# A change to a kernel

A Trainium2 kernel in raw Bass. Each change is traced through the code before it is run; then its result is given, and at the end why.

## The inputs

From the reference program:

~~~python
kernel_name = 'mk_seq_preln_d1_jaxref_r8_a8c573'
_drawn_inputs = setup_inputs
def setup_inputs(seed: int=0):
    np.random.seed(seed)
    _w = jnp.asarray
    def _L0_attn_setup():
        import jax, jax.numpy as jnp
        import numpy as np
        B, T, E, H = (2, 256, 128, 16)
        D = E // H
        key = jax.random.key(seed)
        k = jax.random.split(key, 6)
        return {'x': jax.random.normal(k[0], (B, T, E), dtype=jnp.float32), 'w_att_val': jax.random.normal(k[1], (H, D, D), dtype=jnp.float32) * (6.0 / D) ** 0.5, 'wv_w': jax.random.normal(k[2], (E, E), dtype=jnp.float32) * E ** (-0.5), 'wv_b': jnp.zeros((E,), dtype=jnp.float32), 'out_w': jax.random.normal(k[3], (E, E), dtype=jnp.float32) * E ** (-0.5), 'out_b': jnp.zeros((E,), dtype=jnp.float32)}
    _L0_attn_in = _L0_attn_setup()
    def _L0_ffn_setup():
        import jax, jax.numpy as jnp
        import numpy as np
        B, T, C, E, K, CAP, H = (8, 256, 128, 8, 2, 512, 512)
        key = jax.random.key(seed)
        ks = jax.random.split(key, 6)
        s = 0.02
        return {'x': jax.random.normal(ks[0], (B, T, C), jnp.float32), 'rw1': s * jax.random.normal(ks[1], (C, H), jnp.float32), 'rb1': jnp.zeros((H,), jnp.float32), 'rw2': s * jax.random.normal(ks[2], (H, E), jnp.float32), 'rb2': jnp.zeros((E,), jnp.float32), 'ew1': s * jax.random.normal(ks[3], (E, C, H), jnp.float32), 'eb1': jnp.zeros((E, H), jnp.float32), 'ew2': s * jax.random.normal(ks[4], (E, H, C), jnp.float32), 'eb2': jnp.zeros((E, C), jnp.float32)}
    _L0_ffn_in = _L0_ffn_setup()
    _d = {'L0_attn_x': _L0_attn_in['x'], 'L0_attn_w_att_val': _L0_attn_in['w_att_val'], 'L0_attn_wv_w': _L0_attn_in['wv_w'], 'L0_attn_wv_b': _L0_attn_in['wv_b'], 'L0_attn_out_w': _L0_attn_in['out_w'], 'L0_attn_out_b': _L0_attn_in['out_b'], 'L0_ffn_rw1': _L0_ffn_in['rw1'], 'L0_ffn_rb1': _L0_ffn_in['rb1'], 'L0_ffn_rw2': _L0_ffn_in['rw2'], 'L0_ffn_rb2': _L0_ffn_in['rb2'], 'L0_ffn_ew1': _L0_ffn_in['ew1'], 'L0_ffn_eb1': _L0_ffn_in['eb1'], 'L0_ffn_ew2': _L0_ffn_in['ew2'], 'L0_ffn_eb2': _L0_ffn_in['eb2']}
    _x0 = _d['L0_attn_x']
    _d['L0_attn_x'] = jax.random.normal(jax.random.fold_in(jax.random.key(seed), 1), (8, 512, 128), dtype=_x0.dtype)
    del _x0
    return _d
def setup_inputs(seed=0):
    import zlib
    import numpy as np
    out = dict(_drawn_inputs(seed))
    spreads = {'L0_attn_wv_b': (0.0, 0.1),
     'L0_attn_out_b': (0.0, 0.1),
     'L0_ffn_rb1': (0.0, 0.1),
     'L0_ffn_rb2': (0.0, 0.1),
     'L0_ffn_eb1': (0.0, 0.757),
     'L0_ffn_eb2': (0.0, 0.1)}
    factors = {'L0_ffn_ew1': 2.693}
    for name, (base, spread) in spreads.items():
        noise = np.random.default_rng([zlib.crc32(name.encode()), seed]).standard_normal(out[name].shape)
        drawn = base * np.exp(spread * noise) if base else spread * noise
        out[name] = jnp.asarray(drawn.astype(out[name].dtype))
    for name, factor in factors.items():
        out[name] = (out[name] * factor).astype(out[name].dtype)
    return out
~~~

## The kernel

This version passes the check below. Parts that the changes do not touch are left out, as marked.

~~~python
from contextlib import ExitStack
import concourse.bass as bass
from concourse import mybir
F32 = mybir.dt.float32
BF16 = mybir.dt.bfloat16
I32 = mybir.dt.int32
U32 = mybir.dt.uint32
ALU = mybir.AluOpType
ACT = mybir.ActivationFunctionType
AXIS = mybir.AxisListType
P = 128
NB, T, C = 8, 512, 128
NH, D = 16, 8
TT = T // P
HG = 4
GB = NH // HG
NG = NB * GB
STACK = 64
PARTS = 6
MROW = PARTS * D
NE, CAP, HID = 8, 512, 512
HC = HID // P
NTOK = NB * T
REC = C + 2
SCALE = float(D) ** -0.5
EPS = 1e-5
DROPPED = float(1 << 20)
SLOTS = 8
UNITS = HG * TT
BUSY = (0,)
BANK_PLAIN, BANK_ACC, BANK_SHARED = 3, 5, 6
SHARED = [
    (0, 0, "kT", 2, 0, 0), (0, 2, "qT", 2, 0, 0), (0, 3, "avT", -1, 0, 0), (0, 4, "oT", -1, 1, 0),
    (0, 5, "out", -1, 1, 0), (0, 6, "mT", 1, 0, 0), (0, 7, "zT", 1, 1, 0),
    (1, 0, "kT", 2, 0, 0), (1, 1, "qv", 1, 2, 0), (1, 2, "qT", 2, 0, 0), (1, 3, "avT", -1, 0, 0),
    (1, 4, "qv", 1, 2, 1), (1, 4, "yT", -1, 1, 0), (1, 5, "hid", -1, 4, 0), (1, 6, "mT", 1, 0, 0),
    (1, 7, "hid", -1, 4, 1),
    (2, 0, "kT", 2, 0, 0), (2, 0, "hid", -1, 4, 2), (2, 1, "hid", -1, 4, 3), (2, 2, "qT", 2, 0, 0),
    (2, 3, "avT", -1, 0, 0), (2, 4, "logT", -1, 1, 0), (2, 5, "logit", -1, 1, 0), (2, 6, "mT", 1, 0, 0),
    (3, 0, "kT", 2, 0, 0), (3, 2, "qT", 2, 0, 0), (3, 3, "avT", -1, 0, 0), (3, 4, "rank", -1, 1, 0),
    (3, 6, "mT", 1, 0, 0),
]
USES = ("kT", "qT", "mT", "avT", "oT", "zT", "qv", "out", "yT", "hid", "logT", "logit", "rank")
def live(i, n):
    return not isinstance(i, int) or 0 <= i < n
def need(eng, sem, count):
    if not isinstance(count, int) or count > 0:
        eng.wait_ge(sem, count)
def use_index(b, use):
    g, _, _, off, per, _ = use
    return b + off if per else GB * b + g + off
def use_exists(b, use):
    return live(use_index(b, use), NB if use[4] else NG)
def use_count(b, use):
    i = use_index(b, use)
    return i * use[4] + use[5] + 1 if use[4] else i + 1
def use_before(b, k):
    for back in range(4):
        for n in reversed(range(k if back == 0 else len(SHARED))):
            if use_exists(b - back, SHARED[n]) and use_bank(b - back, n) == use_bank(b, k):
                return SHARED[n][2], use_count(b - back, SHARED[n])
    return None
def use_bank(b, k):
    name, o = SHARED[k][2], SHARED[k][5]
    if isinstance(b, int) and (b, name) == (NB, "hid"):
        return o
    return BANK_SHARED + k % 2
def bank_named(name):
    return use_bank(0, [use[2] for use in SHARED].index(name))
def score_bank(n):
    return 1 if n == GB * UNITS - 1 else n % 3
def scores_before(b, n):
    m = n - 1
    while score_bank(m % (GB * UNITS)) != score_bank(n):
        m -= 1
    return GB * UNITS * b + m + 1
def half(i):
    return i // 2
def run_batches(eng, body):
    body(-1)
    body(0)
    body(1)
    with eng.Fori(2, NB - 2) as b:
        body(b)
    body(NB - 2)
    body(NB - 1)
    body(NB)
def build(nc, x, w_att, wv_w, wv_b, out_w, out_b, rw1, rb1, rw2, rb2, ew1, eb1, ew2, eb2, out):
    rec_d = nc.dram_tensor("dispatched_rows", (NE * CAP, REC), F32).ap()
    y_d = nc.dram_tensor("expert_rows", (2 * NTOK, C), F32).ap()
# ... lines 91 to 94 left out
    with ExitStack() as ctx:
        def sb(name, shape, dt=F32):
            return ctx.enter_context(nc.sbuf_tensor(name, shape, dt))
        def sem(name):
            return ctx.enter_context(nc.semaphore(name))
        ident = sb("ident", [P, P])
        identb = sb("identb", [P, P], BF16)
        before = sb("before", [P, P], BF16)
# ... lines 103 to 132 left out
        ks = [sb(f"ks{i}", [P, HG, T], BF16) for i in range(4)]
        qs = [sb(f"qs{i}", [P, 2, T], BF16) for i in range(2)]
        qm = [sb(f"qm{i}", [P, 2, T], BF16) for i in range(2)]
# ... lines 136 to 161 left out
        over = sb("over", [P, TT, NE])
        addr = sb("addr", [P, 1, TT, NE])
        slot_e = sb("slot_e", [P, 2, TT, NE])
        slot_f = sb("slot_f", [P, 2, TT, 1])
        slot = sb("slot", [P, 2, TT, 1], I32)
        dest = sb("dest", [P, TT, 2])
        blank = sb("blank", [P, 1, TT, REC])
        rec_l = [sb(f"rec_l{i}", [P, TT, REC]) for i in range(2)]
        w1 = [sb(f"w1_{i}", [P, HID]) for i in range(2)]
        w2 = [sb(f"w2_{i}", [P, HC, C]) for i in range(2)]
        b2 = [sb(f"b2_{i}", [P, 1, C]) for i in range(2)]
        meta = [sb(f"meta{i}", [P, TT, 2]) for i in range(2)]
        yb = sb("yb", [P, TT, C])
        xT = [sb(f"xT{i}", [P, CAP]) for i in range(2)]
        hT = [sb(f"hT{i}", [P, HC, CAP]) for i in range(2)]
        y = [sb(f"y{i}", [P, TT, C]) for i in range(2)]
        f_y = [probs[:, i, 0:2, :].rearrange("p k (t c) -> p k t c", t=TT) for i in range(2)]
        f_s = [probs[:, i, 2, :].rearrange("p (t c) -> p t c", t=TT) for i in range(2)]
        f_o = [probs[:, i, 3, :].rearrange("p (t c) -> p t c", t=TT) for i in range(2)]
        ps = ctx.enter_context(nc.psum_tensor("ps", [P, 8, 512], F32))
        plain = [ps[:, BANK_PLAIN + i, :] for i in range(2)]
        acc = ps[:, BANK_ACC, :]
        att_in, raw_in, loaded = sem("att_in"), sem("raw_in"), sem("loaded")
        xa_in, xb_in, x2_out = sem("xa_in"), sem("xb_in"), sem("x2_out")
        blank_out, rec_out = sem("blank_out"), sem("rec_out")
        pool_c, dve_c, act_c, pe_c = sem("pool_c"), sem("dve_c"), sem("act_c"), sem("pe_c")
        pool_waits, dve_waits = sem("pool_waits"), sem("dve_waits")
        kT_done_2 = sem("kT_done_2")
        full = {n: sem(f"{n}_full") for n in USES}
        done = {n: sem(f"{n}_done") for n in USES}
        score_full, exp_done = sem("score_full"), sem("exp_done")
        plain_full, max_done = sem("plain_full"), sem("max_done")
        av_part, av_out = sem("av_part"), sem("av_out")
# ... lines 195 to 203 left out
        def two(name):
            return [sem(f"{name}{r}") for r in range(2)]
        w_in, rl_in, y_out = two("w_in"), two("rl_in"), two("y_out")
        xT_full, xT_done = sem("xT_full"), sem("xT_done")
        h_full, h_act, h_dve = sem("h_full"), sem("h_act"), sem("h_dve")
        y_full, y_bias, y_done, meta_done = sem("y_full"), sem("y_bias"), sem("y_done"), sem("meta_done")
# ... lines 210 to 213 left out
        def _(sp):
# ... lines 215 to 217 left out
            sp.dma_start(w_raw[:, 1, :], out_w).then_inc(raw_in, 16)
            sp.dma_start(b_raw[0:NE * HC, :], eb1.rearrange("e (c p) -> (e c) p", p=P)).then_inc(raw_in, 16)
            sp.dma_start(b_raw[NE * HC:NE * HC + HC, :], rb1.rearrange("(c p) -> c p", p=P)).then_inc(raw_in, 16)
            sp.wait_ge(pool_c, 1)
            sp.dma_start(rw2_s[:, :, 0:NE], rw2.rearrange("(c p) e -> p c e", p=P)).then_inc(loaded, 16)
            def weights_2(e, r):
                sp.dma_start(w2[r][:, :, :], ew2[e].rearrange("(c p) n -> p c n", p=P)).then_inc(w_in[r], 16)
                sp.dma_start(b2[r][:, :, :], eb2[bass.ds(e, 1), :].rearrange("(a b) c -> a b c", a=1)
                             .broadcast_to([P, 1, C])).then_inc(w_in[r], 16)
            def prepare():
                sp.dma_start(rec_d.rearrange("(p e n) r -> p e n r", p=P, n=TT),
                             blank[:, :, :, :].broadcast_to([P, NE, TT, REC])).then_inc(blank_out, 16)
                for k in range(2):
                    for b in range(NB):
                        sp.dma_start(y_v[k, b], blank[:, 0, :, 0:C]).then_inc(blank_out, 16)
                for r in range(2):
                    sp.dma_start(w1[r][:, :], ew1[r]).then_inc(w_in[r], 16)
                    weights_2(r, r)
            def batch(b):
# ... lines 237 to 240 left out
                if live(f, NB):
                    need(sp, z_done, f)
                    sp.dma_start(x_a[:, :, :], x_in[f]).then_inc(xa_in, 16)
                if isinstance(b, int) and b == 0:
                    prepare()
                if live(k, NB):
                    sp.wait_ge(done["out"], k + 1)
                    sp.dma_start(x2_all[:, bass.ds(k, 1), :, :], x2[:, :, :]).then_inc(x2_out, 16)
            run_batches(sp, batch)
            def rows(e, r):
                need(sp, xT_full, e - 1)
                need(sp, meta_done, e - 1)
                sp.dma_start(rec_l[r][:, :, :], rec_v[e]).then_inc(rl_in[r], 16)
            def expert(e, r):
                rows(e, r)
                need(sp, h_full, HC * (e - 1))
                sp.dma_start(w1[r][:, :], ew1[e]).then_inc(w_in[r], 16)
                need(sp, y_bias, e - 1)
                weights_2(e, r)
            sp.wait_ge(rec_out, 16 * 2 * TT * NB)
            rows(0, 0)
            rows(1, 1)
            with sp.Fori(1, NE // 2) as i:
                expert(2 * i, 0)
                expert(2 * i + 1, 1)
            def finish(c, r):
                need(sp, f_sum, c - 1)
                sp.dma_start(f_y[r][:, 0, :, :], y_v[0, c]).then_inc(f_in[r], 16)
                sp.dma_start(f_y[r][:, 1, :, :], y_v[1, c]).then_inc(f_in[r], 16)
            for r in range(2):
                sp.wait_ge(y_out[r], 16 * TT * NE // 2)
            finish(0, 0)
            finish(1, 1)
            with sp.Fori(1, NB // 2) as i:
                finish(2 * i, 0)
                finish(2 * i + 1, 1)
# ... lines 277 to 279 left out
        def _(pe):
# ... lines 281 to 284 left out
            pe.transpose(ps[:, 0, 2 * P:2 * P + NE * HC + HC], b_raw[:, :],
                         ident[0:NE * HC + HC, 0:NE * HC + HC]).then_inc(pe_c, 1)
            pe.wait_ge(act_c, 1)
            pe.wait_ge(pool_c, 2)
            pe.wait_ge(loaded, 16 * 5)
            pe.wait_ge(dve_c, 2)
            def scores(b, G, g, j):
                st, pair = j // 2, j % 2
                if j == 0:
                    need(pe, done["mT"], G + 1)
                for i in range(2):
                    n = UNITS * g + 2 * j + i
                    need(pe, exp_done, scores_before(b, n))
                    pe.matmul(ps[:, score_bank(n), :], ks[g][:, 2 * pair + i, st * P:(st + 1) * P],
                              qm[g % 2][:, pair, :], start=True, stop=True).then_inc(score_full, 1)
            def values(G, g, st):
                if st == 0:
                    need(pe, av_out, G)
                    need(pe, v_done, G + 1)
                need(pe, exp_done, UNITS * G + HG * (st + 1))
                for h in range(HG):
                    mm = pe.matmul(acc[32 * h:32 * h + 32, :], va[g][:, st, h, :], probs[:, st, h, :],
                                   start=(st == 0), stop=(st == TT - 1))
                mm.then_inc(av_part, 1)
            def plain_scores(X, gx, u):
                tt, h = u // HG, u % HG
                if u == 0:
                    need(pe, done["kT"], X + 1)
                    need(pe, kT_done_2, X + 1)
                    need(pe, done["qT"], X + 1)
                need(pe, max_done, TT * HG * X + u - 1)
                pe.matmul(plain[u % 2], qs[gx % 2][:, h // 2, tt * P:(tt + 1) * P],
                          ks[gx % 4][:, h, :], start=True, stop=True).then_inc(plain_full, 1)
            def stack_transposes(shared, src):
                for pair in range(2):
                    for tt in range(TT):
                        n = pair * TT + tt
                        mm = pe.transpose(shared.bitcast(BF16)[:, n * P:(n + 1) * P],
                                          src[:, tt, 2 * pair:2 * pair + 2, :].rearrange("p h c -> p (h c)"),
                                          identb[:, :])
                return mm
            def token_transposes(shared, tile):
                for tt in range(TT):
                    mm = pe.transpose(shared[:, tt * P:(tt + 1) * P], tile(tt), ident[:, :])
                return mm
            def shared_use(b, k):
# ... lines 331 to 384 left out
                elif name == "rank":
                    need(pe, mask_done, i + 1)
                    for n, w in enumerate((before, onesb)):
                        for tt in range(TT):
                            mm = pe.matmul(shared[:, n * NE:(n + 1) * NE], w[:, :], mask[:, tt, :],
                                           start=(tt == 0), stop=(tt == TT - 1))
                mm.then_inc(full[name], 1)
            def batch(b):
                for g in range(GB):
                    G = GB * b + g
                    for j in range(SLOTS):
                        if live(G, NG):
                            scores(b, G, g, j)
                        X, gx = (G + 1, g + 1) if j < 4 else (G + 2, g + 2)
                        uses = [k for k, use in enumerate(SHARED) if use[0:2] == (g, j) and use_exists(b, use)]
                        if live(X, NG):
                            plain_scores(X, gx, (2 * j + 8) % 16)
                        if j == 1 and live(G - 1, NG):
                            values(G - 1, (g - 1) % 4, 3)
                        elif j % 2 and j > 1 and live(G, NG):
                            values(G, g, (j - 3) // 2)
                        elif j % 2 == 0:
                            for k in uses:
                                shared_use(b, k)
                        if live(X, NG):
                            plain_scores(X, gx, (2 * j + 8) % 16 + 1)
                        if j % 2:
                            for k in uses:
                                shared_use(b, k)
            run_batches(pe, batch)
            def rows_T(e, r):
                pe.wait_ge(rl_in[r], 16 * (half(e) + 1))
                need(pe, xT_done, e - 1)
                for n in range(TT):
                    mm = pe.transpose(ps[:, r, n * P:(n + 1) * P], rec_l[r][:, n, 0:C], ident[:, :])
                mm.then_inc(xT_full, 1)
            def first(e, r):
                pe.wait_ge(w_in[r], 48 * (half(e) + 1))
                pe.wait_ge(xT_done, e + 1)
                for c in range(HC):
                    need(pe, h_act if c < 2 else h_dve, 2 * (e - 1) + c % 2 + 1)
                    pe.matmul(ps[:, 2 + c, :], w1[r][:, c * P:(c + 1) * P], xT[r][:, :],
                              start=True, stop=True).then_inc(h_full, 1)
            def second(e, r):
                pe.wait_ge(h_act, 2 * (e + 1))
                pe.wait_ge(h_dve, 2 * (e + 1))
                need(pe, y_bias, e - 1)
                for n in range(TT):
                    o = ps[:, 6 + r, n * C:(n + 1) * C]
                    for c in range(HC):
                        mm = pe.matmul(o, hT[r][:, c, n * P:(n + 1) * P], w2[r][:, c, :],
                                       start=(c == 0), stop=(c == HC - 1))
                mm.then_inc(y_full, 1)
            pe.wait_ge(exp_done, UNITS * NG)
            pe.wait_ge(max_done, TT * HG * NG)
            pe.wait_ge(av_out, NG)
            pe.wait_ge(done["rank"], NB)
            rows_T(0, 0)
            first(0, 0)
            rows_T(1, 1)
            second(0, 0)
            first(1, 1)
            with pe.Fori(1, NE // 2) as i:
                for r in range(2):
                    rows_T(2 * i + r, r)
                    second(2 * i + r - 1, 1 - r)
                    first(2 * i + r, r)
            second(NE - 1, 1)
        @block.scalar
        def _(act):
            def load(dst, src):
                act.dma_start(dst, src).then_inc(loaded, 16)
            load(bv_row[:, :], wv_b.rearrange("(a c) -> a c", a=1).broadcast_to([P, C]))
            load(bo_row[:, :], out_b.rearrange("(a c) -> a c", a=1).broadcast_to([P, C]))
            load(rw1_s[:, :], rw1)
            load(rb2_row[:, :], rb2.rearrange("(a c) -> a c", a=1).broadcast_to([P, NE]))
            act.wait_ge(pool_c, 1)
            act.activation(identb[:, :], ident[:, :], ACT.Copy)
            act.wait_ge(pe_c, 1)
            act.activation(w_qv[:, 1, :], ps[:, 0, 0:P], ACT.Copy)
            act.activation(w_out[:, :], ps[:, 0, P:2 * P], ACT.Copy)
            act.activation(b_hid[:, :], ps[:, 0, 2 * P:2 * P + NE * HC + HC], ACT.Copy).then_inc(act_c, 1)
            act.wait_ge(act_c, 1)
            act.wait_ge(dve_c, 2)
            def exps(G, g, j):
                st, pair = j // 2, j % 2
                need(act, av_part, TT * (G - 1) + st + 1)
                for i in range(2):
                    act.wait_ge(score_full, UNITS * G + 2 * j + i + 1)
                    act.activation(probs[:, st, 2 * pair + i, :], ps[:, score_bank(UNITS * g + 2 * j + i), :],
                                   ACT.Exp, scale=SCALE).then_inc(exp_done, 1)
            def read_out(b, k):
                use = SHARED[k]
                g, _, name, off, _, o = use
                i = use_index(b, use)
                dst, func, bias = None, ACT.Copy, 0.0
                src = ps[:, use_bank(b, k), :]
                if name == "kT":
                    dst = ks[(g + off) % 4][0:STACK, 0:HG:2, :]
                    src = src.bitcast(BF16)[0:STACK, :].rearrange("p (a t) -> p a t", a=2)
                    need(act, score_full, UNITS * (i - 3))
                    if g in BUSY:
                        act.wait_ge(full[name], i + 1)
                        act.activation(ks[(g + off) % 4][STACK:P, 1:HG:2, :],
                                       ps[STACK:P, use_bank(b, k), :].bitcast(BF16)
                                       .rearrange("p (a t) -> p a t", a=2), ACT.Copy).then_inc(kT_done_2, 1)
                elif name == "qT":
                    dst, src = qs[(g + off) % 2][:, :, :].rearrange("p a t -> p (a t)"), src.bitcast(BF16)
                    need(act, plain_full, TT * HG * (i - 1))
                elif name == "oT":
                    dst = oT[:, :]
                    need(act, full["out"], i)
                elif name == "zT":
                    dst = zT[:, :]
                    need(act, full["qv"], 2 * i)
                elif name == "yT":
                    dst = yT[:, :]
                    need(act, full["hid"], HC * i)
                elif name == "qv":
                    dst = qv[:, 2 * o:2 * o + 2, :, :].rearrange("p t a c -> p (t a c)")
                    need(act, split_done, GB * i)
                    need(act, v_done, GB * i)
                elif name == "hid":
                    dst, func, bias = hid[:, o, :], ACT.Relu, b_hid[:, NE * HC + o:NE * HC + o + 1]
                    need(act, full["logT"], i)
                elif name == "logT":
                    dst = logT[:, :]
                    need(act, full["logit"], i)
                else:
                    return
                act.wait_ge(full[name], use_count(b, use))
                act.activation(dst, src, func, bias=bias).then_inc(done[name], 1)
            def batch(b):
                for g in range(GB):
                    G = GB * b + g
                    for j in range(SLOTS):
                        if live(G, NG):
                            exps(G, g, j)
                        if j == 1 and live(G - 1, NG):
                            act.wait_ge(av_part, TT * G)
                            need(act, full["avT"], G - 1)
                            act.activation(av[:, :], acc, ACT.Copy).then_inc(av_out, 1)
                        for k, use in enumerate(SHARED):
                            if use[0:2] == (g, j) and use_exists(b, use):
                                read_out(b, k)
                        if (g, j) == (3, 2) and live(b - 1, NB):
                            act.wait_ge(gap_done, b)
                            act.activation(e_gap[:, :], gap[:, :], ACT.Exp).then_inc(egap_done, 1)
            run_batches(act, batch)
            def expert(e, r):
                act.wait_ge(xT_full, e + 1)
                act.activation(xT[r][:, :], ps[:, r, :], ACT.Copy).then_inc(xT_done, 1)
                need(act, y_full, e - 1)
                for c in range(2):
                    act.wait_ge(h_full, HC * e + c + 1)
                    act.activation(hT[r][:, c, :], ps[:, 2 + c, :], ACT.Relu,
                                   bias=b_hid[:, bass.ds(HC * e + c, 1)]).then_inc(h_act, 1)
            expert(0, 0)
            expert(1, 1)
            with act.Fori(1, NE // 2) as i:
                expert(2 * i, 0)
                expert(2 * i + 1, 1)
            def store(c, r):
                act.wait_ge(f_done, c + 1)
                act.dma_start(out_v[c], f_o[r][:, :, :]).then_inc(done_out[r], 16)
            with act.Fori(0, NB // 2) as i:
                store(2 * i, 0)
                store(2 * i + 1, 1)
        @block.vector
        def _(v):
            v.memset(taken[:, :], 0.0)
            for i in range(4):
                v.memset(qa[i][:, :, :, MROW:STACK], 0.0)
                v.memset(ka[i][:, :, :, MROW + 2:STACK], 0.0)
                ins = v.memset(ka[i][:, :, :, MROW:MROW + 2], 1.0)
            ins.then_inc(dve_c, 1)
            def fill_keys_and_values():
                for i in range(4):
                    v.memset(ks[i][:, :, :], 0.0)
                    v.memset(va[i][:, :, :, D + 1:32], 0.0)
                    ins = v.memset(va[i][:, :, :, D:D + 1], 1.0)
                ins.then_inc(dve_c, 1)
            def statistics(part, src, stat, mv, q, i, ready):
                if part < 2:
                    for tt in (2 * part, 2 * part + 1):
                        v.bn_stats(stat[:, tt, :], src[:, tt, :]).then_inc(q, 1)
                    return
                for tt in range(TT):
                    v.wait_ge(q, TT * i + tt + 1)
                    if not isinstance(i, int):
                        v.sem_inc(dve_waits, 1)
                    a = v.bn_aggr(mv[:, tt, :], stat[:, tt, :])
                a.then_inc(ready, 1)
            def read_out(b, k):
                use = SHARED[k]
                g, _, name, off, _, _ = use
                i = use_index(b, use)
                shared = ps[:, use_bank(b, k), :]
                shared_b = shared.bitcast(BF16)
                if name == "kT" and g not in BUSY:
                    need(v, score_full, UNITS * (i - 3))
                    v.wait_ge(full["kT"], i + 1)
                    v.tensor_copy(ks[(g + off) % 4][STACK:P, 1:HG:2, :],
                                  shared_b[STACK:P, :].rearrange("p (a t) -> p a t", a=2)).then_inc(kT_done_2, 1)
                elif name == "mT":
                    need(v, score_full, UNITS * (i - 1))
                    v.wait_ge(full["mT"], i + 1)
                    v.tensor_copy(qm[(g + off) % 2][:, :, :].rearrange("p a t -> p (a t)"), shared_b)\
                     .then_inc(done["mT"], 1)
                elif name == "avT":
                    t4 = shared.rearrange("p (t h c) -> p t h c", t=TT, h=HG)
                    v.wait_ge(full["avT"], i + 1)
                    v.reciprocal(inv_sum[:, :, :, :], t4[:, :, :, D:D + 1]).then_inc(inv_q, 1)
                    v.wait_ge(inv_q, i + 1)
                    if (g + off) % GB == 0:
                        need(v, full["oT"], b + (g + off) // GB)
                    h0 = HG * ((g + off) % GB)
                    v.tensor_tensor(o_tok[:, :, h0:h0 + HG, :], t4[:, :, :, 0:D],
                                    inv_sum[:, :, :, :].broadcast_to([P, TT, HG, D]), ALU.mult)\
                     .then_inc(done["avT"], 1)
                elif name == "out":
                    v.wait_ge(xbo_done, i + 1)
                    need(v, x2_out, 16 * i)
                    need(v, y_norm, i)
                    v.wait_ge(full["out"], i + 1)
                    v.tensor_tensor(x2[:, :, :].rearrange("p t c -> p (t c)"), shared,
                                    x_bo[:, :, :].rearrange("p t c -> p (t c)"), ALU.add)\
                     .then_inc(done["out"], 1)
            CHAIN = 24
            def route(i, h):
                n = CHAIN * i + (0, 0, 0, 1, 2, 3, 4, 5, 6, 7, 8, 9, 10, 11, 11, 12, 13, 15, 17, 19, 21, 23)[h]
                def step(ins):
                    nonlocal n
                    n += 1
                    ins.then_inc(route_q, 1)
                def last():
                    v.wait_ge(route_q, n)
                def largest(k):
                    step(v.tensor_reduce(top[:, k, :, :], logits[:, :, :], AXIS.X, ALU.max))
                def at_largest(k):
                    step(v.tensor_tensor(tmp[:, :, :], logits[:, :, :], top[:, k, :, :].broadcast_to([P, TT, NE]),
                                         ALU.is_equal))
                def numbered(k):
                    step(v.tensor_tensor(tmp[:, :, :], tmp[:, :, :], falling[:, :, :].broadcast_to([P, TT, NE]),
                                         ALU.mult))
                def first_place(k):
                    step(v.tensor_reduce(pick[:, k, :, :], tmp[:, :, :], AXIS.X, ALU.max))
                def one_hot(k):
                    step(v.tensor_tensor(chosen[:, k, :, :], falling[:, :, :].broadcast_to([P, TT, NE]),
                                         pick[:, k, :, :].broadcast_to([P, TT, NE]), ALU.is_equal))
                if h == 1:
                    v.wait_ge(pool_c, 3)
                    v.wait_ge(full["logit"], i + 1)
                    need(v, egap_done, i)
                    v.tensor_tensor(logits[:, :, :],
                                    ps[:, bank_named("logit"), 0:TT * NE].rearrange("p (t e) -> p t e", t=TT),
                                    rb2_row[:, :].rearrange("p (a e) -> p a e", a=1).broadcast_to([P, TT, NE]),
                                    ALU.add).then_inc(done["logit"], 1)
                elif h == 2:
                    v.wait_ge(done["logit"], i + 1)
                    largest(0)
                elif h in (3, 9):
# ... lines 647 to 678 left out
                elif h == 16:
# ... lines 680 to 682 left out
                    step(v.tensor_tensor(rec[:, :, 1, C], e_gap[:, :], den[:, :], ALU.mult))
                    v.wait_ge(full["rank"], i + 1)
                    v.tensor_tensor(pos[:, 0, :], ps[:, bank_named("rank"), 0:NE], taken[:, :], ALU.add)
                    v.tensor_tensor(taken[:, :], ps[:, bank_named("rank"), NE:2 * NE], taken[:, :], ALU.add)\
                     .then_inc(done["rank"], 1)
                elif h == 17:
                    v.wait_ge(done["rank"], i + 1)
                    step(v.tensor_tensor(pos[:, 1, :], pos[:, 0, :], mask[:, 0, :], ALU.add))
                    last()
# ... lines 692 to 712 left out
            def maximum(X, gx, u):
                if u == 0:
                    need(v, m_done, X - 1)
                v.wait_ge(plain_full, TT * HG * X + u + 1)
                v.tensor_reduce(neg_max[gx % 2][:, u // HG, u % HG, :], plain[u % 2], AXIS.X,
                                ALU.max, negate=True).then_inc(max_done, 1)
            def side_work(b, g, h):
                if g == 1 and live(b + 2, NB) and 4 <= h < 7:
                    if h == 4:
                        v.wait_ge(xa_in, 16 * (b + 3))
                        v.wait_ge(z_done, b + 2)
                    statistics(h - 4, x_a, stat_a, mv_a, st_q, b + 2, stat_a_done)
                if g == 0 and live(b - 1, NB) and 12 <= h < 15:
                    if h == 12:
                        v.wait_ge(done["out"], b)
                    statistics(h - 12, x2, stat_b, mv_b, st2_q, b - 1, stat_b_done)
                if (g, h) >= (2, 11) and live(b - 1, NB):
                    route(b - 1, h - 10 if g == 2 else h + 6)
            def batch(b):
                for g in range(GB):
                    G = GB * b + g
                    for j in range(SLOTS):
                        X, gx = (G + 1, g + 1) if j < 4 else (G + 2, g + 2)
                        if live(X, NG):
                            maximum(X, gx, (2 * j + 8) % 16)
                        uses = [k for k, use in enumerate(SHARED) if use[0:2] == (g, j) and use_exists(b, use)]
                        if j % 2 == 0:
                            for k in uses:
# ... lines 741 to 744 left out
                        side_work(b, g, 2 * j + 1)
                        if j % 2:
                            for k in uses:
                                read_out(b, k)
            v.wait_ge(xa_in, 16)
            for part in range(3):
                statistics(part, x_a, stat_a, mv_a, st_q, 0, stat_a_done)
            fill_keys_and_values()
            v.wait_ge(dve_c, 2)
            v.wait_ge(loaded, 16 * 5)
            run_batches(v, batch)
            def expert(e, r):
                need(v, y_full, e - 1)
                for c in range(2, HC):
                    v.wait_ge(h_full, HC * e + c + 1)
                    v.tensor_scalar(hT[r][:, c, :], ps[:, 2 + c, :], b_hid[:, bass.ds(HC * e + c, 1)], 0.0,
                                    ALU.add, ALU.max).then_inc(h_dve, 1)
            def weigh(e, r):
                v.wait_ge(y_full, e + 1)
                need(v, y_done, e)
                v.tensor_tensor(yb[:, :, :], ps[:, 6 + r, :].rearrange("p (t c) -> p t c", t=TT),
                                b2[r][:, :, :].broadcast_to([P, TT, C]), ALU.add).then_inc(y_bias, 1)
                need(v, y_out[r], 16 * TT * (half(e)))
                v.wait_ge(y_bias, e + 1)
                v.wait_ge(meta_done, e + 1)
                v.tensor_tensor(y[r][:, :, :], yb[:, :, :], meta[r][:, :, 0:1].broadcast_to([P, TT, C]),
                                ALU.mult).then_inc(y_done, 1)
            expert(0, 0)
            weigh(0, 0)
            expert(1, 1)
            with v.Fori(1, NE // 2) as i:
                for r in range(2):
                    weigh(2 * i + r - 1, 1 - r)
                    expert(2 * i + r, r)
            weigh(NE - 1, 1)
            v.wait_ge(x2_out, 16 * NB)
            def finish(c, r):
                v.wait_ge(f_in[r], 32 * (half(c) + 1))
                v.tensor_tensor(f_s[r][:, :, :], f_y[r][:, 0, :, :], f_y[r][:, 1, :, :], ALU.add).then_inc(f_sum, 1)
                v.wait_ge(f_sum, c + 1)
                need(v, done_out[r], 16 * half(c))
                v.tensor_tensor(f_o[r][:, :, :], x2_all[:, bass.ds(c, 1), :, :].rearrange("p a t c -> p (a t) c"),
                                f_s[r][:, :, :], ALU.add).then_inc(f_done, 1)
            finish(0, 0)
            finish(1, 1)
            with v.Fori(1, NB // 2) as i:
                finish(2 * i, 0)
                finish(2 * i + 1, 1)
        @block.gpsimd
        def _(pool):
            q = 0
            def quiet(ins):
                nonlocal q
                q += 1
                ins.then_inc(set_q, 1)
                pool.wait_ge(set_q, q)
# ... lines 801 to 817 left out
            def router_constants():
# ... lines 819 to 829 left out
                pool.iota(dest[:, :, :], pattern=[[1, TT], [NTOK, 2]], base=0, channel_multiplier=TT,
                          allow_small_or_imprecise_dtypes=True).then_inc(pool_c, 1)
                pool.wait_ge(pool_c, 3)
            SET = q + 6
            def hold(semaphore, count):
                need(pool, semaphore, count)
                if not isinstance(count, int):
                    pool.sem_inc(pool_waits, 1)
            def split(X, gx, batches):
# ... lines 839 to 843 left out
                for n, (src, dst, first, second, ready) in enumerate((
# ... lines 845 to 855 left out
                    st = stage[:, n, :, :, :]
                    pool.tensor_scalar(st, s, 1.0, 0.0, ALU.mult, ALU.add).then_inc(split_q, 1)
                    hold(split_q, base + 3 * n + 1)
                    st3 = st.rearrange("p t h (a d) -> p (t h) a d", a=1)
# ... lines 860 to 867 left out
            def values(X, gx):
                i = gx % GB
                need(pool, dve_c, 2)
                need(pool, loaded, 16 * 5)
                hold(av_part, TT * (X - 3))
                for tt in range(TT):
                    ins = pool.tensor_tensor(
                        va[i][:, tt, :, 0:D],
                        qv[:, tt, 1, :].rearrange("p (h d) -> p h d", d=D)[:, HG * i:HG * i + HG, :],
                        bv_row[:, :].rearrange("p (h d) -> p h d", d=D)[:, HG * i:HG * i + HG, :], ALU.add)
                ins.then_inc(v_done, 1)
            def maxima(X, gx):
                i = gx % GB
                m = neg_max[gx % 2]
                hold(full["qT"], X + 1)
                hold(max_done, TT * HG * (X + 1))
                pool.tensor_scalar(qa[i][:, :, :, MROW:MROW + 1], m[:, :, :, :], 1.0, 0.0, ALU.mult, ALU.add)\
                    .then_inc(split_m, 1)
                hold(split_m, SET + X + 1)
                pool.tensor_tensor(qa[i][:, :, :, MROW + 1:MROW + 2], m[:, :, :, :],
                                   qa[i][:, :, :, MROW:MROW + 1], ALU.subtract).then_inc(m_done, 1)
            def normalise(mv, ln, sem_q, i, out_of, src, ready):
                pool.tensor_scalar(ln[:, 0, :], mv[:, :, 1], 1.0, EPS, ALU.mult, ALU.add).then_inc(sem_q, 1)
                pool.tensor_scalar(ln[:, 2, :], mv[:, :, 0], -1.0, 0.0, ALU.mult, ALU.add).then_inc(sem_q, 1)
                hold(sem_q, 3 * i + 2)
                pool.tensor_tensor(ln[:, 1, :], ln[:, 0, :], neg_half[:, :], ALU.pow).then_inc(sem_q, 1)
                hold(sem_q, 3 * i + 3)
                for tt in range(TT):
                    ins = pool.tensor_scalar(out_of(tt), src(tt), ln[:, 2, tt:tt + 1], ln[:, 1, tt:tt + 1],
                                             ALU.add, ALU.mult)
                ins.then_inc(ready, 1)
            def dispatch(k, tiles):
                hold(route_done, k + 1)
                hold(blank_out, 16 * (1 + 2 * NB))
                for tt in tiles:
                    for c in range(2):
                        pool.indirect_dma_start(
                            out=rec_d, out_offset=bass.IndirectOffsetOnAxis(
                                ap=slot[:, c, tt, :].bitcast(U32), axis=0),
                            in_=rec[:, tt, c, :], in_offset=None, bounds_check=NE * CAP - 1,
                            oob_is_err=False).then_inc(rec_out, 16)
            def batch(b):
                for g in range(GB):
                    G = GB * b + g
                    def next_split(X, gx):
                        if live(X, NG):
                            hold(z_done, b + gx // GB + 1)
                            split(X, gx, b + gx // GB + 1)
                    def next_maxima():
                        if live(G + 1, NG):
                            maxima(G + 1, g + 1)
# ... lines 919 to 935 left out
                    elif g == 1:
                        if live(b - 1, NB):
# ... lines 938 to 943 left out
                            pool.tensor_scalar(rec[:, :, :, C + 1].bitcast(I32), dest[:, :, :], 1.0, 0.0,
                                               ALU.mult, ALU.add).then_inc(dest_q, 1)
                            hold(dest_q, 2 * k + 1)
                            pool.tensor_scalar(dest[:, :, :], dest[:, :, :], 1.0, float(T), ALU.mult, ALU.add)\
                                .then_inc(dest_q, 1)
                            hold(dest_q, 2 * k + 2)
                        next_maxima()
                        next_split(G + 3, g + 3)
# ... lines 952 to 957 left out
                        next_split(G + 4, g + 4)
                    if live(G + 3, NG):
                        values(G + 3, g + 3)
                    if g == 2 and live(b, NB):
                        hold(xb_in, 16 * (b + 1))
                        hold(done["out"], b)
                        pool.tensor_tensor(x_bo[:, :, :], x_b[:, :, :],
                                           bo_row[:, :].rearrange("p (a c) -> p a c", a=1).broadcast_to([P, TT, C]),
                                           ALU.add).then_inc(xbo_done, 1)
            run_batches(pool, batch)
            dispatch(NB - 1, range(TT))
            def scatter(e, r):
                hold(y_done, e + 1)
                for n in range(TT):
                    pool.indirect_dma_start(
                        out=y_d, out_offset=bass.IndirectOffsetOnAxis(
                            ap=meta[r][:, n, 1:2].bitcast(U32), axis=0),
                        in_=y[r][:, n, :], in_offset=None, bounds_check=2 * NTOK - 1,
                        oob_is_err=False).then_inc(y_out[r], 16)
            def routing_of(e, r):
                hold(rl_in[r], 16 * (half(e) + 1))
                hold(y_out[r], 16 * TT * half(e))
                pool.tensor_copy(meta[r][:, :, :].bitcast(I32), rec_l[r][:, :, C:C + 2].bitcast(I32))\
                    .then_inc(meta_done, 1)
                hold(meta_done, e + 1)
            routing_of(0, 0)
            routing_of(1, 1)
            scatter(0, 0)
            scatter(1, 1)
            with pool.Fori(1, NE // 2) as i:
                for r in range(2):
                    routing_of(2 * i + r, r)
                    scatter(2 * i + r, r)
_INS = ['L0_attn_x', 'L0_attn_w_att_val', 'L0_attn_wv_w', 'L0_attn_wv_b', 'L0_attn_out_w', 'L0_attn_out_b',
        'L0_ffn_rw1', 'L0_ffn_rb1', 'L0_ffn_rw2', 'L0_ffn_rb2', 'L0_ffn_ew1', 'L0_ffn_eb1', 'L0_ffn_ew2',
        'L0_ffn_eb2']
_OUTS = [((NB, T, C), 'float32')]
def kernel(**inputs):
    import numpy as _np
    import concourse.bacc as _bacc
    from concourse import mybir as _mybir
# ... lines 999 to 1001 left out
    for name in _INS:
        a = _np.ascontiguousarray(inputs[name])
        arrays[f"in_{name}_dram"] = a
        args.append(nc.dram_tensor(f"in_{name}_dram", a.shape, _mybir.dt.from_np(a.dtype), kind="ExternalInput").ap())
    for i, (shape, dtype) in enumerate(_OUTS):
        dt = _mybir.dt.from_np(_np.dtype(dtype))
        args.append(nc.dram_tensor(f"out_{i}_dram", shape, dt, kind="ExternalOutput").ap())
# ... lines 1009 to 1013 left out
~~~

## The check

Each version is built for the chip and then run in the instruction-level simulator with its race detector on. The run must end, and the outputs must be finite and agree with the reference within bounds. A version can fail by a data race, a semaphore race, a deadlock, NaN or inf, wrong values, a read of memory that it has not written, or a refusal by the build. The simulator fills memory that was never written with NaN and refuses most reads of bytes that still belong to an earlier tile.

## Change 1, to the kernel above

~~~diff
--- before.py
+++ after.py
@@ -27,7 +27,6 @@
 DROPPED = float(1 << 20)
 SLOTS = 8
 UNITS = HG * TT
-BUSY = (0,)
 BANK_PLAIN, BANK_ACC, BANK_SHARED = 3, 5, 6
 SHARED = [
     (0, 0, "kT", 2, 0, 0), (0, 2, "qT", 2, 0, 0), (0, 3, "avT", -1, 0, 0), (0, 4, "oT", -1, 1, 0),
@@ -171,7 +170,7 @@
         w2 = [sb(f"w2_{i}", [P, HC, C]) for i in range(2)]
         b2 = [sb(f"b2_{i}", [P, 1, C]) for i in range(2)]
         meta = [sb(f"meta{i}", [P, TT, 2]) for i in range(2)]
-        yb = sb("yb", [P, TT, C])
+        yb = [sb(f"yb{i}", [P, TT, C]) for i in range(2)]
         xT = [sb(f"xT{i}", [P, CAP]) for i in range(2)]
         hT = [sb(f"hT{i}", [P, HC, CAP]) for i in range(2)]
         y = [sb(f"y{i}", [P, TT, C]) for i in range(2)]
@@ -418,10 +417,10 @@
                 for n in range(TT):
                     mm = pe.transpose(ps[:, r, n * P:(n + 1) * P], rec_l[r][:, n, 0:C], ident[:, :])
                 mm.then_inc(xT_full, 1)
-            def first(e, r):
+            def first(e, r, chunks):
                 pe.wait_ge(w_in[r], 48 * (half(e) + 1))
                 pe.wait_ge(xT_done, e + 1)
-                for c in range(HC):
+                for c in chunks:
                     need(pe, h_act if c < 2 else h_dve, 2 * (e - 1) + c % 2 + 1)
                     pe.matmul(ps[:, 2 + c, :], w1[r][:, c * P:(c + 1) * P], xT[r][:, :],
                               start=True, stop=True).then_inc(h_full, 1)
@@ -430,25 +429,29 @@
                 pe.wait_ge(h_dve, 2 * (e + 1))
                 need(pe, y_bias, e - 1)
                 for n in range(TT):
-                    o = ps[:, 6 + r, n * C:(n + 1) * C]
                     for c in range(HC):
-                        mm = pe.matmul(o, hT[r][:, c, n * P:(n + 1) * P], w2[r][:, c, :],
-                                       start=(c == 0), stop=(c == HC - 1))
+                        mm = pe.matmul(ps[:, 6 + r, n * C:(n + 1) * C], hT[r][:, c, n * P:(n + 1) * P],
+                                       w2[r][:, c, :], start=(c == 0), stop=(c == HC - 1))
                 mm.then_inc(y_full, 1)
+            def expert(e, r, last=False):
+                first(e, r, (0, 1))
+                second(e - 1, 1 - r)
+                first(e, r, (2, 3))
+                if not last:
+                    rows_T(e + 1, 1 - r)
             pe.wait_ge(exp_done, UNITS * NG)
             pe.wait_ge(max_done, TT * HG * NG)
             pe.wait_ge(av_out, NG)
             pe.wait_ge(done["rank"], NB)
             rows_T(0, 0)
-            first(0, 0)
+            first(0, 0, range(HC))
             rows_T(1, 1)
-            second(0, 0)
-            first(1, 1)
-            with pe.Fori(1, NE // 2) as i:
-                for r in range(2):
-                    rows_T(2 * i + r, r)
-                    second(2 * i + r - 1, 1 - r)
-                    first(2 * i + r, r)
+            expert(1, 1)
+            with pe.Fori(1, NE // 2 - 1) as i:
+                expert(2 * i, 0)
+                expert(2 * i + 1, 1)
+            expert(NE - 2, 0)
+            expert(NE - 1, 1, last=True)
             second(NE - 1, 1)
         @block.scalar
         def _(act):
@@ -483,14 +486,12 @@
                     dst = ks[(g + off) % 4][0:STACK, 0:HG:2, :]
                     src = src.bitcast(BF16)[0:STACK, :].rearrange("p (a t) -> p a t", a=2)
                     need(act, score_full, UNITS * (i - 3))
-                    if g in BUSY:
-                        act.wait_ge(full[name], i + 1)
-                        act.activation(ks[(g + off) % 4][STACK:P, 1:HG:2, :],
-                                       ps[STACK:P, use_bank(b, k), :].bitcast(BF16)
-                                       .rearrange("p (a t) -> p a t", a=2), ACT.Copy).then_inc(kT_done_2, 1)
                 elif name == "qT":
                     dst, src = qs[(g + off) % 2][:, :, :].rearrange("p a t -> p (a t)"), src.bitcast(BF16)
                     need(act, plain_full, TT * HG * (i - 1))
+                elif name == "mT":
+                    dst, src = qm[(g + off) % 2][:, :, :].rearrange("p a t -> p (a t)"), src.bitcast(BF16)
+                    need(act, score_full, UNITS * (i - 1))
                 elif name == "oT":
                     dst = oT[:, :]
                     need(act, full["out"], i)
@@ -581,16 +582,11 @@
                 i = use_index(b, use)
                 shared = ps[:, use_bank(b, k), :]
                 shared_b = shared.bitcast(BF16)
-                if name == "kT" and g not in BUSY:
+                if name == "kT":
                     need(v, score_full, UNITS * (i - 3))
                     v.wait_ge(full["kT"], i + 1)
                     v.tensor_copy(ks[(g + off) % 4][STACK:P, 1:HG:2, :],
                                   shared_b[STACK:P, :].rearrange("p (a t) -> p a t", a=2)).then_inc(kT_done_2, 1)
-                elif name == "mT":
-                    need(v, score_full, UNITS * (i - 1))
-                    v.wait_ge(full["mT"], i + 1)
-                    v.tensor_copy(qm[(g + off) % 2][:, :, :].rearrange("p a t -> p (a t)"), shared_b)\
-                     .then_inc(done["mT"], 1)
                 elif name == "avT":
                     t4 = shared.rearrange("p (t h c) -> p t h c", t=TT, h=HG)
                     v.wait_ge(full["avT"], i + 1)
@@ -760,15 +756,15 @@
                     v.tensor_scalar(hT[r][:, c, :], ps[:, 2 + c, :], b_hid[:, bass.ds(HC * e + c, 1)], 0.0,
                                     ALU.add, ALU.max).then_inc(h_dve, 1)
             def weigh(e, r):
+                need(v, y_out[r], 16 * TT * (half(e)))
+                v.wait_ge(meta_done, e + 1)
                 v.wait_ge(y_full, e + 1)
-                need(v, y_done, e)
-                v.tensor_tensor(yb[:, :, :], ps[:, 6 + r, :].rearrange("p (t c) -> p t c", t=TT),
+                v.tensor_tensor(yb[r][:, :, :], ps[:, 6 + r, :].rearrange("p (t c) -> p t c", t=TT),
                                 b2[r][:, :, :].broadcast_to([P, TT, C]), ALU.add).then_inc(y_bias, 1)
-                need(v, y_out[r], 16 * TT * (half(e)))
                 v.wait_ge(y_bias, e + 1)
-                v.wait_ge(meta_done, e + 1)
-                v.tensor_tensor(y[r][:, :, :], yb[:, :, :], meta[r][:, :, 0:1].broadcast_to([P, TT, C]),
-                                ALU.mult).then_inc(y_done, 1)
+                for n in range(TT):
+                    v.tensor_tensor(y[r][:, n, :], yb[r][:, n, :],
+                                    meta[r][:, n, 0:1].broadcast_to([P, C]), ALU.mult).then_inc(y_done, 1)
             expert(0, 0)
             weigh(0, 0)
             expert(1, 1)
@@ -967,8 +963,8 @@
             run_batches(pool, batch)
             dispatch(NB - 1, range(TT))
             def scatter(e, r):
-                hold(y_done, e + 1)
                 for n in range(TT):
+                    hold(y_done, TT * e + n + 1)
                     pool.indirect_dma_start(
                         out=y_d, out_offset=bass.IndirectOffsetOnAxis(
                             ap=meta[r][:, n, 1:2].bitcast(U32), axis=0),
~~~

### Trace

1. Hunks in order.
- `BUSY` is removed.
- `yb` becomes two SBUF buffers `[P, TT, C]`.
- PE `first` takes `chunks`; `second` inlines `o`; a new PE `expert` issues first(0,1), second(e-1), first(2,3), rows_T(e+1). Touches banks 0-7, `h_full`, `h_act`, `h_dve`, `xT_full`, `y_full`.
- ACT loses its upper kT copy for g = 0 and gains the mT read-out into `qm`, with `done["mT"]`.
- DVE does the upper kT copy for every g and loses mT.
- DVE `weigh`: waits moved, `need(v, y_done, e)` removed, multiply split in TT = 4 parts, so `y_done` rises 4 per expert.
- Pool `scatter` holds on `y_done >= TT * e + n + 1`.

2. Partly left out: `shared_use` (its bank waits), `batch`, `route`, `split`. Nothing below rests on them.

3. kT at g = 0. `k = 0`, bank 6. ACT reads partitions 0:64, DVE reads 64:128, both after `full["kT"]`. Bank collision? The Trainium skill, "PSUM — Partial Sum Buffer", states that two engines on different quadrants of one bank run clean; these are quadrants 0-1 against 2-3. Destinations `ks[2][0:STACK, 0:HG:2]` and `ks[2][STACK:P, 1:HG:2]` are disjoint. `kT_done_2` still rises once per index, now from one engine in order. The removed ACT block carried `act.wait_ge(full[name], i + 1)`, which the common tail repeats. On DVE the copy keeps `need(v, score_full, UNITS * (i - 3))`. At b = -1, g = 0: i = -2, not live; b = 0 gives i = 2. Closed.

4. mT on ACT. `func` is Copy, `bias` 0.0, source bf16 `[P, 1024]` from PSUM, destination `qm` flattened to 2 × 512 = 1024, the same form as qT. With i = G + 1 the write goes to `qm[(g+1) % 2]`, last read by scores of group G - 1, which end at `score_full = 16G`; the wait is `UNITS * (i - 1) = 16G`. The reader has `need(pe, done["mT"], G + 1)`. A cycle? ACT at (g, 6) waits on `full["mT"]`, issued by PE at (g, 6) after scores j = 6, which need only earlier exps. PE's scores at j = 7 follow that use, and ACT's exps at j = 7 follow the copy. No instruction waits backwards. DVE's removed waits guarded only the removed copy.

5. PE order: rows_T(0), first(0, all), rows_T(1), then for e = 1: first(1,(0,1)), second(0), first(1,(2,3)), rows_T(2); e = 2..5 in the loop (i = 1, 2); e = 6; e = 7 without rows_T; second(7). `h_full` still counts 4e + c + 1 in issue order; rows_T covers 0..7.

6. Bank and buffer guards. first(e, c<2) has `h_act >= 2(e-1) + c + 1`, freeing bank 2 + c; c = 2, 3 likewise on `h_dve`. ACT's write of `hT[r]` for expert e has `need(act, y_full, e - 1)`, second(e-2), which PE issued in expert(e-1). `xT[r]` overwritten for e: its readers, first(e-2), precede rows_T(e) on PE, and `xT_full` is attached to the last transpose. rows_T(e+1) into bank 1 - r has `xT_done >= e`, ACT's copy of expert e - 1. second's `need(pe, y_bias, e - 1)` frees bank 6 + r. All hold.

7. Does the earlier first(e) stall against SP? For e = 2, `w_in[0] >= 96` needs weights_2(2), behind `y_bias >= 1`, the add of weigh(0). That needs `y_full >= 1` (second(0), issued in expert(1)) and, newly, `meta_done >= 1`, from routing_of(0) on `rl_in[0]`. Both are reachable.

8. Does rows_T(e+1) stall? rows_T(3), at the end of PE expert(2), needs SP's rows(3), which comes after SP's expert(2) (`h_full >= 4`, `y_bias >= 1`) and needs `xT_full >= 2`, `meta_done >= 2`. All are met. rows_T(4): SP expert(3) needs `y_bias >= 2` (weigh(1) after second(1)), then `meta_done >= 3`: Pool's routing_of(2) follows scatter(1), needing `y_done` 5..8 from weigh(1), and `y_out[0] >= 64`. rows_T(5): `meta_done >= 4`, routing_of(3) after scatter(2), after weigh(2), after second(2), issued inside PE expert(3), before rows_T(5) in expert(4). In general rows_T(e+1) needs second(e-2), already issued. For e + 1 = 7: routing_of(5), scatter(4), second(4) in expert(5). No cycle.

9. Moved waits in `weigh(e)`. `meta_done >= e + 1` now gates `y_bias`. routing_of(e) needs scatter(e-1), hence weigh(e-1), earlier on DVE, and rows(e), which needs `y_bias >= e - 2` through SP's expert(e-1) and `meta_done >= e - 1`. For e = 7: `y_bias >= 5` (weigh(4)), `meta_done >= 6`. DVE's expert(e) sits after weigh(e-1), which needs second(e-1), which needs `h_dve >= 2e` from DVE's expert(e-1), already past. All arrows point back.

10. The removed `need(v, y_done, e)` ordered the write of `yb` after the previous multiply's read. Now the add of weigh(e) writes `yb[r]`, last read by the multiplies of weigh(e-2). Is that unordered? `need(v, y_out[r], 16 * TT * half(e))` stands first. For e = 2 it is 64: the four DMAs of scatter(0), each issued after `hold(y_done, n + 1)`, n = 0..3. The Trainium skill, "DMA: Bandwidth & Descriptors", warns that a shared semaphore can be filled by a later DMA's early increments; here the next DMAs on `y_out[0]` belong to scatter(2), which needs `y_done >= 9` from this very weigh(2), so 64 is all four complete. For e = 7: half(7) = 3, 192, scatter(1), (3), (5). The same wait frees `y[r]`. First reads of `yb[0]`, `yb[1]` follow the add through `v.wait_ge(y_bias, e + 1)`.

11. `y_done` counting. Only DVE increments it, by 1 per multiply; count 4e + n + 1 is tile n of expert e: e = 0 gives 1..4, e = 3 gives 13..16, e = 7 gives 29..32. The DMA reads `y[r][:, n, :]` while DVE writes n + 1, disjoint bytes; both only read `meta[r]`. In the printed lines no other waiter on `y_done` remains. `meta[r]` overwritten by routing_of(e) holds `y_out[r] >= 64 half(e)`, which implies the multiplies of e - 2 finished. Consecutive waits in Pool's loop are each followed by `pool.sem_inc(pool_waits, 1)` in `hold`.

12. Operands and space. `meta[r][:, n, 0:1]` is `[P, 1]` broadcast to `[P, C]`, against `[P, C]` slices; two SBUF inputs both start at partition 0. The add takes one PSUM input. Growth is 4 × 128 × 4 = 2048 bytes per partition; the total cannot be formed. Three waits now lead the add inside a loop; whether the builder limits that, the Trainium skill does not say.

13. Weighing. No traced fault appears in counts, banks or wait order. The riskiest new access is the write of `yb[r]` without the `y_done` wait, closed by `need(v, y_out[r], 16 * TT * (half(e)))` through `hold(y_done, TT * e + n + 1)`. Residual risk lies in the unprinted bank waits of `shared_use`, the extra 2 KiB and the stacked waits. The version is expected to pass.

Verdict before the run: it passes the check (chance of passing: 77 in 100).

### Result

The version passed the check.

## Why change 1 passed

A near version failed with a data race:

~~~text
PsumBankConflict: PSUM bank conflict (core 0): DVE READ(ps) and the earlier PE WRITE(ps) both use PSUM bank 6, partitions 0-31, and nothing orders them: the earlier instruction is PE instruction #2783 and engine DVE is only synchronized with PE instructions through #2773.
Prior Instruction I-3478 :  PE Matmult out=[dt.float32@ps_set+3456:[[4096, 128], [1, 128]]] in=[dt.float32@w2_0_set+128:[[512, 128], [1, 128]], dt.float32@hT0_set+896:[[2048, 128], [1, 128]]] start_tensor_calc=False stop_tensor_calc=False tile_size=(128, 128) tile_position=(0, 0) 
[cut]
~~~

From that version to this one (the hunks that bear on the fault; 3 others are left out):

~~~diff
--- before.py
+++ after.py
@@ -428,10 +428,10 @@
                 pe.wait_ge(h_act, 2 * (e + 1))
                 pe.wait_ge(h_dve, 2 * (e + 1))
-                need(pe, y_bias, TT * (e - 1))
+                need(pe, y_bias, e - 1)
                 for n in range(TT):
                     for c in range(HC):
                         mm = pe.matmul(ps[:, 6 + r, n * C:(n + 1) * C], hT[r][:, c, n * P:(n + 1) * P],
                                        w2[r][:, c, :], start=(c == 0), stop=(c == HC - 1))
-                    mm.then_inc(y_full, 1)
+                mm.then_inc(y_full, 1)
             def expert(e, r, last=False):
                 first(e, r, (0, 1))
@@ -759,10 +759,9 @@
                 need(v, y_out[r], 16 * TT * (half(e)))
                 v.wait_ge(meta_done, e + 1)
+                v.wait_ge(y_full, e + 1)
+                v.tensor_tensor(yb[r][:, :, :], ps[:, 6 + r, :].rearrange("p (t c) -> p t c", t=TT),
+                                b2[r][:, :, :].broadcast_to([P, TT, C]), ALU.add).then_inc(y_bias, 1)
+                v.wait_ge(y_bias, e + 1)
                 for n in range(TT):
-                    v.wait_ge(y_full, TT * e + n + 1)
-                    v.tensor_tensor(yb[r][:, n, :], ps[:, 6 + r, n * C:(n + 1) * C], b2[r][:, 0, :], ALU.add)\
-                     .then_inc(y_bias, 1)
-                for n in range(TT):
-                    v.wait_ge(y_bias, TT * e + n + 1)
                     v.tensor_tensor(y[r][:, n, :], yb[r][:, n, :],
                                     meta[r][:, n, 0:1].broadcast_to([P, C]), ALU.mult).then_inc(y_done, 1)
~~~

The easiest place to break was the hand-over of PSUM bank `6 + r` from `second` to `weigh`. `second` writes all TT = 4 column ranges `n * C:(n + 1) * C` into one bank (4 × 128 = 512 fp32). Here `mm.then_inc(y_full, 1)` stands after both loops, on the last of 16 matmuls, and `v.wait_ge(y_full, e + 1)` precedes the single add. The Trainium skill, "PSUM — Partial Sum Buffer", states that matmuls complete in program order and that two engines collide on one bank × quadrant even at disjoint columns, so the guard must cover the bank.

The near version incremented `y_full` inside the `n` loop and read a range after `y_full >= TT * e + n + 1`. The message names I-3478: `w2_0` offset 128 is c = 1, `hT0` offset 896 = 512 + 3 × 128 is n = 3, `ps` offset 3456 = 6 × 512 + 384. That is matmul 14 of 16; ten earlier, #2773, is matmul 4, the end of n = 0. The reader is therefore likely the n = 0 add, on other columns of bank 6.

The kept split touches only SBUF; `yb[r]` reuse is closed by the `y_out[r]` wait.

The trace in hindsight. Step 10 closed the one removed wait with correct counts (64 for e = 2, 192 for e = 7); steps 7 to 9 closed the deadlock risk, step 11 the new `y_done` count. One statement is false, the closing claim of step 2 (see below), and step 9's "routing_of(e) needs scatter(e-1)" holds only from e = 2, since `routing_of(1, 1)` stands before `scatter(0, 0)`; this only removes a dependency. The trace missed this: step 6 checked bank `6 + r` only from DVE back to PE (`y_bias`), and step 7 treated `y_full` only as reachable, so the guard the near version lost was not tested. Step 3 leaned on left-out lines: no printed line of `shared_use` guards PE's reuse of bank 6 after DVE's kT copy, and step 4's claim of no cycle needs the unprinted waits of PE's mT use, despite step 2's "Nothing below rests on them". The pass settles the 2048 bytes and the stacked waits for the build; the chip was not run.

To carry over. When a PSUM evacuation is split into per-tile steps, check whether the tiles share a bank and quadrant with matmuls still to come: unless PE waits for the reader before it issues those matmuls, the reader's wait must count the last matmul into that bank, not the last into its own columns. The later SBUF-only steps can be split per tile if every waiter's count is rescaled.
